# A change to a kernel

A Trainium2 kernel in raw Bass. Each change is traced through the code before it is run; then its result is given, and at the end why.

## The inputs

The reference program's inputs, by name, type and shape:

~~~text
L0_attn_x: float32 [8, 512, 128]
L0_attn_Wq: float32 [128, 128]
L0_attn_Wk: float32 [128, 128]
L0_attn_Wv: float32 [128, 128]
L0_attn_Wo: float32 [128, 128]
L0_attn_wA: float32 [128, 32]
L0_attn_wB: float32 [32, 128]
L0_attn_conv_w: float32 [128, 3]
L0_attn_beta_w: float32 [128, 16]
L0_attn_g_w: float32 [128, 16]
L0_attn_g_b: float32 [16]
L0_attn_qnorm_w: float32 [8]
L0_attn_knorm_w: float32 [8]
L0_ffn_keys: float32 [16, 128]
L0_ffn_w1: float32 [16, 512, 128]
L0_ffn_b1: float32 [16, 512]
L0_ffn_w2: float32 [16, 128, 512]
L0_ffn_b2: float32 [16, 128]
L0_ffn_rw: float32 [16, 128]
L0_ffn_rb: float32 [16]
L0_c: float32 [8, 128]
L0_wmod: float32 [128, 768]
L1_attn_W_in: float32 [128, 288]
L1_attn_w_conv: float32 [4, 1, 288]
L1_attn_b_conv: float32 [288]
L1_attn_theta: float32 [1, 1, 32, 4, 4]
L1_attn_decay_slopes: float32 [28]
L1_attn_anchor_slopes: float32 [4]
L1_attn_score_scale: float32 [32]
L1_attn_deriv_logits: float32 [3]
L1_attn_norm_scale: float32 [32]
L1_attn_W_re: float32 [16, 4]
L1_attn_W_im: float32 [16, 4]
L1_attn_W_out: float32 [128, 128]
L1_ffn_W_fc: float32 [512, 128]
L1_ffn_W_proj: float32 [128, 512]
L1_c: float32 [8, 128]
L1_wmod: float32 [128, 768]
~~~

## The kernel

This version passes the check below. Parts that the changes do not touch are left out, as marked.

~~~python
import itertools
import math
import numpy as np
import concourse.bass as bass
from concourse import mybir
from contextlib import ExitStack
F32, BF16 = mybir.dt.float32, mybir.dt.bfloat16
ACT, ALU, AX = mybir.ActivationFunctionType, mybir.AluOpType, mybir.AxisListType
B, T, D = 8, 512, 128
NT = T // 128
H, DH = 16, 8
G4 = 4
# ... lines 13 to 19 left out
CONST = {}
def const_columns():
    at = 0
    for name, width in (("ident", 128), ("block8", 128), ("gather", 8 * 128), ("spread", 8 * 128),
# ... lines 24 to 30 left out
NCONST = const_columns()
def constants():
# ... lines 33 to 38 left out
    put("ident", p == q)
# ... lines 40 to 62 left out
    def __init__(self, sem, times=1, rounds=None):
        self.sem, self.times, self.rounds = sem, times, rounds
# ... lines 65 to 164 left out
def warm(nc, out, square):
    while True:
        nc.tensor.matmul(out, square, square, start=True, stop=True, skip_group_check=True)
        yield
# ... lines 169 to 172 left out
def weave(order, **streams):
    for name in order:
        next(streams[name], None)
    for name, left in streams.items():
        if name != 'w':
            for _ in left:
                pass
def layer0_attention(nc, ps, xs, cst, wts, mods, dram, hrows, R):
    ctx = ExitStack()
    with ctx:
        def sb(name, shape, dt=F32):
            return ctx.enter_context(nc.sbuf_tensor("a_" + name, shape, dt))
# ... lines 185 to 193 left out
        def con(name):
            lo, hi = CONST[name]
            return cst[:, lo:hi]
# ... lines 197 to 246 left out
        on, oT, yg = Pt[:, 1, :], Pt[:, 2, :], Pt[:, 0, :]
# ... lines 248 to 304 left out
        V = RouteEvents(ev, phase.routes, phase.backs)
# ... lines 306 to 355 left out
        def _(po):
# ... lines 357 to 416 left out
            weave('', f=front(False))
            po.wait_ge(*setup_pool())
            next_phase(po, e_uU, e_uX, e_tS)
            weave(ORDER['po'], b=back(), f=front(True))
            for n in range(2, B):
                next_phase(po, e_uU, e_uX, e_tS, e_x, e_mulv)
                weave(ORDER_ROUTE['po'], b=back(), f=front(True), r=route_pool(nc, po, R, V, hrows))
# ... lines 424 to 430 left out
            weave(ORDER_END['po'], b=back(), r=itertools.chain(blanks(), route_pool(nc, po, R, V, hrows, pace=[e_max(8 + 2 * n) for n in range(16)])))
# ... lines 432 to 436 left out
        def _(act):
# ... lines 438 to 569 left out
            weave('', f=front(slice(0, 1), False))
            next_phase(act, e_tokc)
            weave(ORDER['act'], b=back(), f=front(slice(1, 2), True))
            for n in range(2, B):
                next_phase(act, e_tokc, e_oT)
                weave(ORDER_ROUTE['act'], b=back(), f=front(slice(n, n + 1), True),
                      r=route_scalar(nc, act, ps, mods, R, V, slice(n - 2, n - 1)))
            next_phase(act, e_tokc, e_oT)
            weave(ORDER_END['act'], b=back(), r=route_scalar(nc, act, ps, mods, R, V, slice(B - 2, B - 1)))
# ... lines 579 to 583 left out
        def _(ve):
            def constants():
                nc.vector.tensor_copy(identb[:, :], con("ident"))
# ... lines 587 to 892 left out
            weave('fff' + 'c' * 5, f=front(of_sample(0), False), c=constants())
            ve.wait_ge(*setup())
            next_phase(ve, e_mc)
            weave(ORDER_BEGIN['ve'], b=back(all_of(0), True), f=front(of_sample(1), True),
                  r=route_begin_vector(nc, ve, ps, R, V))
            for n in range(2, B):
                next_phase(ve, e_mc, e_end, *([V.into] if n >= 3 else [V.begun]))
                weave(ORDER_ROUTE['ve'], b=back(all_of(n - 1), True), f=front(of_sample(n), True, n - 1),
# ... lines 901 to 906 left out
            weave(ORDER_END['ve'], b=back(all_of(B - 1), False),
# ... lines 908 to 913 left out
        def _(pe):
            mm = nc.tensor.matmul
            def front(over_back, routing=False):
                pe.wait_ge(*e_xn())
                for t in range(NT):
                    last = nc.tensor.transpose(ps[:, 0, 128 * t:128 * t + 128], xn[:, t, :], con("ident"))
# ... lines 920 to 998 left out
                for t in range(NT):
                    last = nc.tensor.transpose(ps[:, 0, 128 * t:128 * t + 128], bw[:, 128 * t:128 * t + 128], con("ident"))
# ... lines 1001 to 1003 left out
                for t in range(NT):
                    last = nc.tensor.transpose(ps[:, 1, 128 * t:128 * t + 128], X2[:, 1, 128 * t:128 * t + 128], con("ident"))
# ... lines 1006 to 1025 left out
            def back():
                for t in range(NT):
                    last = nc.tensor.transpose(ps[:, 6, 128 * t:128 * t + 128], vf[:, 128 * t:128 * t + 128], con("ident"))
# ... lines 1029 to 1031 left out
                for n in range(1, NB):
                    yield
                    r = 7 - n
                    if n in (1, 2):
# ... lines 1036 to 1038 left out
                        for t in range(2):
                            for half in range(2):
                                last = nc.tensor.transpose(ps[:, 7, 256 * t + 128 * half:256 * t + 128 * half + 128],
                                                           Sd[:, half, 256 * (n - 1) + 128 * t:256 * (n - 1) + 128 * t + 128],
                                                           con("ident"))
# ... lines 1044 to 1132 left out
                for half in range(2):
                    for t in range(NT):
                        last = nc.tensor.transpose(ps[:, 5 + half, 128 * t:128 * t + 128],
                                                   Sdt[:, t, 128 * half:128 * half + 128], con("ident"))
# ... lines 1137 to 1191 left out
                def turned_sum(i):
                    yield
                    pe.wait_ge(*e_raw(i))
                    for g in range(G4):
                        mm(ps[:, 4 + i, 128 * g:128 * g + 128], raws[i][:, 128 * g:128 * g + 128], con("ident"),
                           start=g == 0, stop=False, skip_group_check=True)
                    pe.wait_ge(*e_far())
                    mm(ps[:, 4 + i, :].rearrange("p (h c) -> p h c", c=32)[:, :, 0:DH],
                       oi[:, 128 * i:128 * i + 128], con("ident"), start=False, stop=True,
# ... lines 1201 to 1216 left out
                for t in range(NT):
                    last = nc.tensor.transpose(ps[:, 4, 128 * t:128 * t + 128], on[:, 128 * t:128 * t + 128], con("ident"))
# ... lines 1219 to 1228 left out
            weave(ORDER_FIRST, f=front(False), w=warm(nc, ps[:, 7, 0:128], con("ident")))
            next_phase(pe, e_m)
            weave(ORDER_BEGIN['pe'], b=back(), f=front(True, False),
                  r=itertools.chain(wait_for(pe, gaps()["xT"]), route_begin_tensor(nc, pe, ps, R, V)))
            for n in range(2, B):
                next_phase(pe, e_tail)
                weave(ORDER_ROUTE['pe'], b=back(), f=front(True, True), r=route_tensor(nc, pe, ps, cst, R, V, gaps()))
            next_phase(pe, e_tail)
            weave(ORDER_END['pe'], b=back(), w=warm(nc, ps[:, 3, 0:128], con("ident")), r=route_tensor(nc, pe, ps, cst, R, V))
# ... lines 1238 to 1240 left out
PAGES = (B * T * TOPK + E * (PAGE - 1)) // PAGE
# ... lines 1242 to 1275 left out
        self.sem, self.times = sem, times
# ... lines 1277 to 1288 left out
class Routing:
    def __init__(self, nc, ctx):
        def sb(name, shape, dt=F32):
            return ctx.enter_context(nc.sbuf_tensor("r_" + name, shape, dt))
# ... lines 1293 to 1316 left out
        self.sem, self.at, self.names, self.rounds = sem, at, names, rounds
    def __call__(self, k=-1):
        return self.sem, self.names * self.rounds() + self.at[k]
class RouteEvents:
# ... lines 1321 to 1325 left out
    def __init__(self, ev, rounds=lambda: 0, loads=None):
# ... lines 1327 to 1333 left out
        by_tensor = steps(ev("route_tensor").sem, self.TENSOR)
# ... lines 1335 to 1366 left out
def route_pool(nc, po, R, V, hrows, filled=False, pace=()):
# ... lines 1368 to 1405 left out
def route_vector(nc, ve, xs, ps, R, V, tile, free=()):
# ... lines 1407 to 1450 left out
    nc.vector.tensor_tensor(R.rank, R.seq, R.const("before").unsqueeze(2).broadcast_to([128, NT, E]),
                            ALU.subtract).then_inc(V.rank.sem, 1)
# ... lines 1453 to 1516 left out
def route_tensor(nc, pe, ps, cst, R, V, gaps=None):
    mm = nc.tensor.matmul
    ident = cst[:, CONST["ident"][0]:CONST["ident"][1]]
# ... lines 1520 to 1524 left out
    for t in range(NT):
        last = nc.tensor.transpose(ps[:, 0, 128 * t:128 * t + 128], R.xn[:, t, :], ident)
# ... lines 1527 to 1529 left out
    gap("back")
    for t in range(NT):
        last = nc.tensor.transpose(ps[:, 1, 128 * t:128 * t + 128], R.hT[:, 128 * t:128 * t + 128], ident)
    last.then_inc(V.back.sem, 1)
    yield
    pe.wait_ge(*V.hsq())
    pe.wait_ge(*V.loaded())
    gap("log")
    for t in range(NT):
        tok = slice(128 * t, 128 * t + 128)
        out = ps[:, 2, E * t:E * t + E]
        mm(out, R.hT[:, tok], R.kr[:, :], start=True, stop=False, skip_group_check=True)
        last = mm(out, R.hsq[:, tok], R.const("minus"), start=False, stop=True, skip_group_check=True)
    last.then_inc(V.log.sem, 1)
    yield
    pe.wait_ge(*V.chosen())
    gap("count")
    by_expert = R.chosen.rearrange("p n e -> p e n")
    mm(ps[:, 0, 0:E * NT], R.const("ones"), by_expert, start=True, stop=True, skip_group_check=True)
    mm(ps[:, 0, E * NT:2 * E * NT], R.const("below"), by_expert, start=True, stop=True,
       skip_group_check=True).then_inc(V.count.sem, 1)
    yield
    pe.wait_ge(*V.share())
    pe.wait_ge(*V.htok(0))
    gap("turn")
    for t in range(NT):
        last = nc.tensor.transpose(ps[0:E, 1, 128 * t:128 * t + 128], R.share[:, t, :], ident)
    last.then_inc(V.turn.sem, 1)
    yield
    pe.wait_ge(*V.turned())
    gap("bias")
    for t in range(NT):
        last = mm(ps[:, 2, 128 * t:128 * t + 128], R.turned[:, 128 * t:128 * t + 128], R.b2, start=True, stop=True,
                  skip_group_check=True)
    last.then_inc(V.bias.sem, 1)
def layer0_experts(nc, dram, ps, xs, cst, mods, silu, G, hrows, yrows, early, R, ahead):
    ctx = ExitStack()
    with ctx:
        def sb(name, shape, dt=F32):
            return ctx.enter_context(nc.sbuf_tensor("b_" + name, shape, dt))
        def ev(name, n=1):
            return Event(ctx.enter_context(nc.semaphore("b_" + name)), n)
        NTT = B * NT
        I32 = mybir.dt.int32
        ident = cst[:, CONST["ident"][0]:CONST["ident"][1]]
        we, stage = sb("w", [128, E, WE]), sb("stage", [128, 3, WE])
        DEEP = 10
        hrow, hTp = sb("hrow", [128, DEEP, ROW]), sb("hTp", [128, 2, PAGE])
        hid, orow = sb("hid", [128, 2, NF, PAGE]), sb("orow", [128, DEEP, D])
        R.place(sb("flat", [128, ROUTE_FLAT])[:, :], sb("table", [128, ROUTE["rb"].stop])[:, :], sb("b2", [E, D])[:, :],
                sb("gate", [128, D])[:, :], sb("htok", [128, NT, TOPK, ROW]))
        V = RouteEvents(ev)
        load, need, pages, end = sb("load", [128, E]), sb("need", [128, E]), sb("pages", [128, E]), sb("end", [128, E])
        jump = sb("jump", [128, E])
        past = sb("past", [PAGE, 2, E])
        owner_f, owner = sb("owner_f", [PAGE, 2]), sb("owner", [PAGE, 2], I32)
        first_f, first = sb("first_f", [PAGE, 2]), sb("first", [PAGE, 2], I32)
        number, trash, target = sb("number", [PAGE, 2]), sb("trash", [128, PAGES]), sb("target", [128, DEEP], I32)
        def of_page(table, p):
            return table[p % PAGE:p % PAGE + 1, p // PAGE:p // PAGE + 1]
        e_target = ev("target", PAGES)
        e_number, e_loaded, e_early = ev("number", 32), ev("loaded", 16 * E), ev("early", 16 * len(early))
        e_need, e_past, e_owner, e_first = ev("need", 5), ev("past", 5), ev("owner"), ev("first")
        e_hrow = [ev(f"hrow{i}") for i in range(DEEP)]
        e_kept = [ev(f"kept{i}") for i in range(DEEP)]
        e_turn, e_turned, e_stage = ev("turn", PAGES), ev("turned", PAGES), ev("stage", PAGES)
        e_hid, e_gelu, e_out, e_row = ev("hid", PAGES), ev("gelu", PAGES), ev("out", PAGES), ev("orow", PAGES)
        block = ctx.enter_context(nc.Block())
        @block.sync
        def _(sp):
            route_load(sp, dram, R, V, B - 1)
            sp.dma_start(number[:, :], dram["number"]).then_inc(e_number.sem, 16)
            sp.dma_start(trash[:, :], dram["trash"]).then_inc(e_number.sem, 16)
            for e in range(E):
                sp.dma_start(we[:, e, :], dram["wexp"][:, e, :]).then_inc(e_loaded.sem, 16)
            for k in early:
                sp.dma_start(early[k], dram["s_" + k]).then_inc(e_early.sem, 16)
            sp.dma_start(ahead.wmod, dram["wmod"][:, 1, :]).then_inc(G.wmod.sem, 16)
            sp.wait_ge(*R.filled())
            sp.wait_ge(*e_first())
# ... lines 1610 to 1616 stand in the diff
                sp.wait_ge(e_kept[i].sem, 16 * len(range(i, PAGES, DEEP)))
            ahead.load(sp, yrows, 0)
        @block.gpsimd
        def _(po):
            for _ in route_pool(nc, po, R, V, hrows, filled=True):
                pass
            for p in range(PAGES):
                po.wait_ge(*e_row(p))
                po.wait_ge(*e_target(p))
                nc.gpsimd.indirect_dma_start(yrows, bass.IndirectOffsetOnAxis(target[:, p % DEEP:p % DEEP + 1], 0),
                                             orow[:, p % DEEP, :], None).then_inc(e_kept[p % DEEP].sem, 16)
            for i in range(DEEP):
                po.wait_ge(e_kept[i].sem, 16 * len(range(i, PAGES, DEEP)))
            po.wait_ge(*e_early())
        @block.scalar
        def _(act):
            for _ in route_scalar(nc, act, ps, mods, R, V, bass.ds(B - 1, 1)):
                pass
            for p in range(PAGES):
                act.wait_ge(*e_hid(p))
                if p >= 2:
                    act.wait_ge(*e_out(p - 2))
                for f in range(NF):
                    last = nc.scalar.activation(hid[:, p % 2, f, :], ps[:, p % 2, 128 * f:128 * f + 128], ACT.Gelu,
                                                bias=stage[:, p % 3, AT_B1 + f:AT_B1 + f + 1])
                last.then_inc(e_gelu.sem, 1)
        @block.vector
        def _(ve):
            def plan():
                ve.wait_ge(*V.next())
                nc.vector.tensor_tensor(load[:, :], R.free, R.const("region"), ALU.subtract).then_inc(e_need.sem, 1)
                yield
                ve.wait_ge(*e_need(0))
                nc.vector.tensor_scalar(need[:, :], load[:, :], (PAGE - 1) / 2, 1.0 / PAGE, ALU.add, ALU.mult).then_inc(e_need.sem, 1)
                yield
                ve.wait_ge(*e_need(1))
                nc.vector.tensor_scalar(pages[:, :], need[:, :], MAGIC, -MAGIC, ALU.add, ALU.add).then_inc(e_need.sem, 1)
                yield
                ve.wait_ge(*e_need(2))
                nc.vector.tensor_tensor_scan(end[:, :], R.const("ones")[:, 0:E], pages[:, :], 0.0, ALU.mult, ALU.add).then_inc(e_need.sem, 1)
                nc.vector.tensor_scalar(jump[:, :], pages[:, :], -float(PAGE), float(CAP), ALU.mult, ALU.add).then_inc(e_need.sem, 1)
                yield
                ve.wait_ge(*e_need())
                ve.wait_ge(*e_number())
                nc.vector.tensor_tensor(past[:, :, :], number[:, :].unsqueeze(2).broadcast_to([PAGE, 2, E]),
                                        end[:, :].unsqueeze(1).broadcast_to([PAGE, 2, E]), ALU.is_ge).then_inc(e_past.sem, 1)
                yield
                ve.wait_ge(*e_past(0))
                nc.vector.tensor_reduce(owner_f[:, :], past[:, :, :], AX.X, ALU.add).then_inc(e_past.sem, 1)
                yield
                ve.wait_ge(*e_past(1))
                nc.vector.tensor_scalar(owner_f[:, :], owner_f[:, :], E - 1.0, None, ALU.min).then_inc(e_past.sem, 1)
                nc.vector.tensor_tensor(past[:, :, :], past[:, :, :], jump[:, :].unsqueeze(1).broadcast_to([PAGE, 2, E]),
                                        ALU.mult).then_inc(e_past.sem, 1)
                yield
                ve.wait_ge(*e_past(2))
                nc.vector.tensor_copy(owner[:, :], owner_f[:, :]).then_inc(e_owner.sem, 1)
                yield
                ve.wait_ge(*e_past(3))
                nc.vector.tensor_reduce(first_f[:, :], past[:, :, :], AX.X, ALU.add).then_inc(e_past.sem, 1)
                yield
                ve.wait_ge(*e_past())
                nc.vector.scalar_tensor_tensor(first[:, :], number[:, :], float(PAGE), first_f[:, :], ALU.mult,
                                               ALU.add).then_inc(e_first.sem, 1)
            routing, planning = route_vector(nc, ve, xs, ps, R, V, lambda t: slice((B - 1) * NT + t, (B - 1) * NT + t + 1)), plan()
            weave(ROUTE_THEN_PLAN, r=routing, p=planning)
            ve.wait_ge(*V.into())
            ve.wait_ge(*e_owner())
            ve.wait_ge(*e_loaded())
            owners = [ve.value_load(of_page(owner, 0), min_val=0, max_val=E - 1)]
            def weights(p):
                if p >= 3:
                    ve.wait_ge(*e_out(p - 3))
                nc.vector.tensor_copy(stage[:, p % 3, :], we[:, bass.ds(owners.pop(), 1), :]).then_inc(e_stage.sem, 1)
                if p + 1 < PAGES:
                    owners.append(ve.value_load(of_page(owner, p + 1), min_val=0, max_val=E - 1))
            def constants():
                wz, wb = early["taps"], early["wbd"]
                ve.wait_ge(*e_early())
                nc.vector.tensor_copy(ahead.wide, silu[:, 1, :].unsqueeze(2).broadcast_to([128, B, 128])).then_inc(G.wide.sem, 1)
                for s in range(TAPS):
                    yield
                    nc.vector.tensor_tensor(wz[:, s, :], early["win"], wz[:, s, :], ALU.mult).then_inc(ahead.s_wz.sem, 1)
                yield
                nc.vector.tensor_tensor(ahead.col[:, 0:1], early["bcs"], early["sscale"], ALU.mult).then_inc(ahead.s_wz.sem, 1)
                nc.vector.tensor_scalar(ahead.col[:, 1:2], early["bcg"], -1.0, None, ALU.mult).then_inc(ahead.s_wz.sem, 1)
                nc.vector.tensor_scalar(ahead.th[:, :], early["theta"], 1.0 / (2.0 * np.pi), None, ALU.mult).then_inc(ahead.s_wz.sem, 1)
                for n in range(2 * M):
                    yield
                    nc.vector.tensor_scalar(wb[:, n % 2, n // 2, :], wb[:, n % 2, n // 2, :],
                                            early["ns"][:, (n % 2) * M + n // 2:(n % 2) * M + n // 2 + 1], None,
                                            ALU.mult).then_inc(ahead.s_wz.sem, 1)
            later = constants()
            weights(0)
            weights(1)
            for p in range(PAGES + 3):
                if p < PAGES:
                    ve.wait_ge(*e_turn(p))
# ... lines 1715 to 1720 stand in the diff
                if r >= 0:
                    ve.wait_ge(*e_out(r))
                    if r >= DEEP:
                        ve.wait_ge(e_kept[r % DEEP].sem, 16 * (r // DEEP))
                    nc.vector.tensor_scalar(orow[:, r % DEEP, :], ps[:, 4 + r % 2, 0:D], hrow[:, r % DEEP, D + 1:D + 2], None,
                                            ALU.mult).then_inc(e_row.sem, 1)
                if 2 <= p + 0 < PAGES:
                    weights(p)
                if p >= PAGES // 2:
                    next(later, None)
# ... lines 1731 to 1737 stand in the diff
                    pe.wait_ge(e_hrow[p % DEEP].sem, 16 * (p // DEEP + 1))
                    if p >= 2:
                        pe.wait_ge(*e_turned(p - 2))
                    nc.tensor.transpose(ps[:, 2 + p % 2, 0:PAGE], hrow[:, p % DEEP, 0:D], ident).then_inc(e_turn.sem, 1)
                q = p - 2
                if 0 <= q < PAGES:
                    pe.wait_ge(*e_turned(q))
                    pe.wait_ge(*e_stage(q))
                    if q >= 2:
                        pe.wait_ge(*e_gelu(q - 2))
                    for f in range(NF):
                        last = mm(ps[:, q % 2, 128 * f:128 * f + 128], stage[:, q % 3, 128 * f:128 * f + 128],
                                  hTp[:, q % 2, :], start=True, stop=True, skip_group_check=True)
                    last.then_inc(e_hid.sem, 1)
                r = p - 3
                if r >= 0:
                    pe.wait_ge(*e_gelu(r))
                    if r >= 2:
                        pe.wait_ge(*e_row(r - 2))
                    for f in range(NF):
                        last = mm(ps[:, 4 + r % 2, 0:D], hid[:, r % 2, f, :], stage[:, r % 3, F + D * f:F + D * f + D],
                                  start=f == 0, stop=f == NF - 1, skip_group_check=True)
                    last.then_inc(e_out.sem, 1)
            pe.wait_ge(*G.wide(1))
            pe.wait_ge(*G.wmod(1))
            pe.wait_ge(*e_row())
            for j in range(4):
                gate_rows(nc, ps[:, GATE_BANKS[j], :], ahead.wide, ahead.wmod, j).then_inc(G.rows.sem, 1)
def layouts_layer1(v):
    def bd(wt):
        out = np.zeros((KH, HD, M, KH, HD), np.float32)
        for k in range(KH):
            out[k, :, :, k, :] = wt.reshape(HD, M, HD)
        return out.reshape(128, M, 128)
    def wide(a):
        return np.concatenate([a[..., 0:2 * D], np.repeat(a[..., 2 * D:], HD, -1)], -1)
    def heads(a):
        return np.repeat(np.asarray(a, np.float32).reshape(KH, -1), HD, 0)
    ns = v["L1_attn_norm_scale"].reshape(2, HD, M)
    taps = wide(v["L1_attn_w_conv"][:, 0, :])
    bc = v["L1_attn_b_conv"].reshape(-1, 1)
    t = np.arange(T, dtype=np.float32)[None, :]
    anchors = v["L1_attn_anchor_slopes"].shape[0]
    pos = np.where(np.arange(KH)[:, None] < KH - anchors, T - 1 - t, t).astype(np.float32)
    return {"s_win": wide(v["L1_attn_W_in"]), "s_taps": np.tile(taps[None], (128, 1, 1)),
            "s_wbd": np.stack([bd(v["L1_attn_W_re"]), bd(v["L1_attn_W_im"])], 1),
            "s_ns": np.tile(ns.transpose(1, 0, 2).reshape(HD, 2 * M), (KH, 1)),
            "s_bcv": bc[0:D], "s_bcg": bc[D:2 * D], "s_bcs": heads(bc[2 * D:]),
            "s_theta": v["L1_attn_theta"].reshape(KH * HD, M), "s_pos": heads(pos),
            "s_slope": heads(np.concatenate([v["L1_attn_decay_slopes"], v["L1_attn_anchor_slopes"]])),
            "s_sscale": heads(v["L1_attn_score_scale"]),
            "s_deriv": np.tile(v["L1_attn_deriv_logits"].reshape(1, 3), (128, 1)),
            "s_wout": v["L1_attn_W_out"], "s_fc": v["L1_ffn_W_fc"].T,
            "s_proj": v["L1_ffn_W_proj"].T.reshape(NF, 128, D).transpose(1, 0, 2)}
MAGIC = 1.5 * 2.0 ** 23
TURN = 6.283185
STEPS, DECAY, THRESHOLD = 5, 0.9, 1.0
FOLD = 12
def layer1(nc, dram, ps, xs, cst, mods, G, out, yrows, wts, R, ahead):
    ctx = ExitStack()
    with ctx:
        def sb(name, shape, dt=F32):
            return ctx.enter_context(nc.sbuf_tensor("c_" + name, shape, dt))
        def ev(name, n=1):
            return Tally(nc.alloc_semaphore("c_" + name), n)
        def con(name):
            lo, hi = CONST[name]
            return cst[:, lo:hi]
        def tokens(ap):
            return ap.rearrange("p (t d) -> p t d", d=D)
        SCORE, VAL, GATE = slice(2 * D, 3 * D), slice(0, D), slice(D, 2 * D)
        XT, ZV, ZG, ZS, EVEN, SUM, MIX, ODD = range(8)
        stats, mv = sb("stats", [128, 2, NT, 6]), sb("mv", [128, 2, NT, 2])
        lnv, rstd, xn = sb("lnv", [128, 2, NT]), sb("rstd", [128, 2, NT]), sb("xn", [128, 2, NT, D])
        hT, wz = sb("hT", [128, 2, T]), wts["taps"]
        th, wb, sp0, der = ahead.th, wts["wbd"], sb("sp0", [128, 4]), sb("der", [128, 6])
        col, ones, timew = ahead.col, sb("ones", [128, T]), sb("timew", [128, T])
        wout, gate3 = sb("wout", [128, B, D]), sb("gate3", [128, B, D])
        sraw, sclip, prob, pw = sb("sraw", [128, T]), sb("sclip", [128, T]), sb("prob", [128, T]), sb("pw", [128, T])
        val, slope, curve, poly = sb("val", [128, T]), sb("lin", [128, T]), sb("curve", [128, T]), sb("poly", [128, T])
# ... lines 1818 to 1860 left out
        def _(po):
# ... lines 1862 to 1905 left out
            weave(ORDER_C["po"], k=scaled(), f=each(front), m=each(middle), s=each(spikes))
        @block.scalar
        def _(act):
# ... lines 1909 to 2045 left out
            weave(ORDER_C["act"], f=each(front), m=each(middle), b=each(back))
        @block.vector
        def _(ve):
# ... lines 2049 to 2204 left out
            weave(ORDER_C["ve"], g=each(gather), d=derived(), k=gates(), f=each(front), m=each(middle), b=each(back), s=each(spikes))
        @block.tensor
        def _(pe):
# ... lines 2208 to 2213 left out
            def front(b):
# ... lines 2215 to 2217 left out
                for t in range(NT):
                    last = nc.tensor.transpose(ps[:, XT, 128 * t:128 * t + 128], xn[:, 0, t, :], con("ident"))
# ... lines 2220 to 2252 left out
            def back(b):
# ... lines 2254 to 2266 left out
                for t in range(NT):
                    last = nc.tensor.transpose(ps[:, ODD, 128 * t:128 * t + 128], xn[:, 1, t, :], con("ident"))
# ... lines 2269 to 2288 left out
            weave(ORDER_C["pe"], w=warm(nc, ps[:, ZV, 0:128], con("ident")), f=each(front), m=each(middle), b=each(back))
INPUTS = {}
def prologue(nc, dram, ps, xs, cst, w, mods, silu, G):
    ctx = ExitStack()
    with ctx:
# ... lines 2294 to 2302 left out
        e_rest, e_kept = ev("rest", 16 * (2 + len(small))), ev("kept", 16 * 2)
        block = ctx.enter_context(nc.Block())
        @block.sync
        def _(sp):
# ... lines 2307 to 2309 left out
            sp.dma_start(cst[:, :], dram["const"]).then_inc(e_rest.sem, 16)
# ... lines 2311 to 2313 left out
            for i in range(2):
                sp.dma_start(dram[f"s_gate{i}"], gates[:, i, :, :]).then_inc(e_kept.sem, 16)
            sp.wait_ge(*e_kept())
# ... lines 2317 to 2358 left out
class Ahead:
    def __init__(self, nc, ctx):
        def sb(name, shape):
            return ctx.enter_context(nc.sbuf_tensor("d_" + name, shape, F32))
# ... lines 2363 to 2398 left out
def program(nc, dram, out, rows):
    ctx = ExitStack()
    with ctx:
        ps = ctx.enter_context(nc.psum_tensor("ps", [128, 8, 512], F32))
        xs = ctx.enter_context(nc.sbuf_tensor("xs", [128, B * NT, D], F32))
        cst = ctx.enter_context(nc.sbuf_tensor("cst", [128, NCONST], F32))
        mods = ctx.enter_context(nc.sbuf_tensor("mods", [128, 4, 2, B], F32))
        R = Routing(nc, ctx)
        silu = ctx.enter_context(nc.sbuf_tensor("silu", [128, 2, B], F32))
        G = Gates(nc)
        with ExitStack() as ctx_a:
            w = places(nc, ctx_a, dram, ATTENTION_WEIGHTS)
            prologue(nc, dram, ps, xs, cst, w, mods, silu, G)
            layer0_attention(nc, ps, xs, cst, w, mods, dram, rows[0], R)
        early = places(nc, ctx, dram, LAYER1_WEIGHTS)
        ahead = Ahead(nc, ctx)
        layer0_experts(nc, dram, ps, xs, cst, mods, silu, G, *rows, early, R, ahead)
        layer1(nc, dram, ps, xs, cst, mods, G, out, rows[1], early, R, ahead)
# ... lines 2417 to 2447 left out
~~~

## The check

Each version is built for the chip and then run in the instruction-level simulator with its race detector on. The run must end, and the outputs must be finite and agree with the reference within bounds. A version can fail by a data race, a semaphore race, a deadlock, NaN or inf, wrong values, a read of memory that it has not written, or a refusal by the build. The simulator fills memory that was never written with NaN and refuses most reads of bytes that still belong to an earlier tile.

## Change 1, to the kernel above

~~~diff
--- before.py
+++ after.py
@@ -1610,7 +1610,8 @@
             sp.wait_ge(*R.sent(B))
             for p in range(PAGES):
                 if p >= DEEP:
-                    sp.wait_ge(e_kept[p % DEEP].sem, 16 * (p // DEEP))
+                    sp.wait_ge(*e_row(p - DEEP))
+                    sp.wait_ge(*e_target(p - DEEP))
                 at = sp.value_load(of_page(first, p), min_val=0, max_val=ROWS - PAGE)
                 sp.dma_start(hrow[:, p % DEEP, :], hrows[bass.ds(at, PAGE), :]).then_inc(e_hrow[p % DEEP].sem, 16)
             for i in range(DEEP):
@@ -1715,6 +1716,8 @@
                     if p >= 2:
                         ve.wait_ge(*e_hid(p - 2))
                     nc.vector.tensor_copy(hTp[:, p % 2, :], ps[:, 2 + p % 2, 0:PAGE]).then_inc(e_turned.sem, 1)
+                    if p >= DEEP:
+                        ve.wait_ge(e_kept[p % DEEP].sem, 16 * (p // DEEP))
                     nc.vector.tensor_tensor(target[:, p % DEEP:p % DEEP + 1], hrow[:, p % DEEP, D:D + 1], trash[:, p:p + 1],
                                             ALU.min).then_inc(e_target.sem, 1)
                 r = p - 3
@@ -1731,7 +1734,7 @@
         @block.tensor
         def _(pe):
             mm = nc.tensor.matmul
-            weave('w' * 7 + 'rwww' * 7 + 'w' * 80, r=route_tensor(nc, pe, ps, cst, R, V), w=warm(nc, ps[:, 7, 0:128], ident))
+            weave('w' * 7 + 'rwww' * 7 + 'w' * 24, r=route_tensor(nc, pe, ps, cst, R, V), w=warm(nc, ps[:, 7, 0:128], ident))
             pe.wait_ge(*V.into())
             for p in range(PAGES + 3):
                 if p < PAGES:
~~~

### Trace

1. The hunks.
 - Sync loop: for `p >= DEEP`, the wait on `e_kept[p % DEEP]` becomes waits on `e_row(p - DEEP)` and `e_target(p - DEEP)`, ahead of the load into `hrow[:, p % DEEP, :]`.
 - Vector loop: for `p >= DEEP`, a wait on `e_kept[p % DEEP]` at `16 * (p // DEEP)` now precedes the write of `target[:, p % DEEP]`.
 - Tensor: the warm-up tail shrinks from 80 to 24 matmuls in PSUM bank 7.

2. Who reads an `hrow` slot? Three instructions are printed: the PE transpose of columns 0:D, the vector `ALU.min` reading column D, and the vector `orow` multiply reading column D+1. The indirect DMA reads only `orow` and `target`, so `e_kept` was a stronger condition than the `hrow` slot itself needs.

3. Load p=10, slot 0. The sync engine waits for `e_row(0)` and `e_target(0)`. The `orow` multiply of page 0 carries `.then_inc(e_row.sem, 1)`, and the `ALU.min` of page 0 carries `.then_inc(e_target.sem, 1)`, so both vector reads have completed. The transpose of page 0 increments `e_turn`, and the vector engine passed `e_turn(0)` before that `ALU.min`. All three reads are therefore ordered before the overwrite. For p=25, slot 5, the same holds with page 15. For the last page, PAGES-1, it holds with page PAGES-11.

4. Which protections rode on the removed wait? Formerly `e_kept` reached the vector engine through `hrow` load, `e_hrow`, transpose and `e_turn`, which also kept `target[:, p % DEEP]` from being rewritten under the scatter of page p-10. That chain is gone. The new line restores it: at p=10 the vector engine waits for `e_kept[0] >= 16`, and at p=25 for `e_kept[5] >= 32`. The scatter of page 0 is the first increment on `e_kept[0]`, and that of page 15 is the second on `e_kept[5]`. The full 16 means that the DMA has finished, as the Trainium skill's DMA page says, so its read of the offsets is over.

5. The `orow` slot: at r=10, reached at p=13, `ve.wait_ge(e_kept[r % DEEP].sem, 16 * (r // DEEP))` still stands, ahead of the write. It does not rely on the removed line.

6. Can two DMAs on one semaphore fill each other's count? On `e_kept[0]`, the scatter of page 10 needs `e_row(10)` and `e_target(10)`, both issued after the vector wait for 16, so page 0 supplies all 16. On `e_hrow[0]`, the load of page 10 follows `e_row(0)`. That follows `e_out(0)`, whose PE instructions stand after the PE's wait for `e_hrow[0] >= 16`. Neither count can be mixed. `e_row` and `e_target` are incremented only by the vector engine, which is strict FIFO.

7. Does the new vector wait close a cycle? At trip p=10 it needs scatter 0, hence `e_row(0)` from vector trip 3 and `e_target(0)` from trip 0, both earlier. The `e_turned` increment of trip 10 also stands ahead of the wait. Sync load 10 needs vector trip 3; that needs `e_out(0)` from PE trip 3, which needs loads 0 to 3, already issued. At p=25 the needs are vector trip 18 and loads up to 18. At the end, trips PAGES to PAGES+2 skip the new wait, and r runs to PAGES-1, so every scatter is released. No cycle appears.

8. Event indices: `e_row` is `ev("orow", PAGES)` and `e_target` is `ev("target", PAGES)`. The new argument p-DEEP is 0 at p=10, so it never turns negative. The body of `Event.__call__` is left out, but the Pool loop calls both with the same page index.

9. Could unordered scatters now overlap more in `yrows`? Scatter p follows `e_target(p)`, which follows completion of scatter p-10. At most ten remain in flight, as before. Target values come from the same expression.

10. The warm-up tail: the matmuls write `ps[:, 7, 0:128]` with `start=True` and signal nothing. `weave` drains stream `r` whatever the order string holds, so no routing step is lost. The page loop uses banks 0 to 5 and still begins after `pe.wait_ge(*V.into())`. Only clock warmth and timing change. The body of `gate_rows` is left out; nothing printed reads the warm-up product.

11. Weighing: no fault was found. The riskiest new access is the early refill of `hrow`, closed by the two waits on `e_row(p - DEEP)` and `e_target(p - DEEP)`. The next is the `target` rewrite, closed by the added vector wait on `e_kept`. The forecast is that the version passes.

Verdict before the run: it passes the check (chance of passing: 94 in 100).

### Result

The version passed the check.

## Why change 1 passed

A near version failed with a data race:

~~~text
RaceCondition: Single-core race (core 0)
WRITE(b_target) without proper synchronization with prior op READ(b_target) that updates b_kept0 to 16, but this WRITE only waited on b_kept0 >= 0.
Prior Instruction I-20253 :  PL DMACopy out=[dt.float32@rows_y_set:[[128, 34688], [1, 128]]] in=[dt.float32@b_orow_set:[[1280, 128], [1, 128]], dt.int32@b_target_set:[[10, 128], [1, 1]], R[Pool_last_index_20251]] queue=qPoolDynamic mode=Copy oob_is_err=True cce_op=AluOpType.bypass single_packet=False ant_dge_precooked=False  update:S[b_kept0]+=16
[cut]
~~~

From that version to this one:

~~~diff
--- before.py
+++ after.py
@@ -1717,4 +1717,6 @@
                         ve.wait_ge(*e_hid(p - 2))
                     nc.vector.tensor_copy(hTp[:, p % 2, :], ps[:, 2 + p % 2, 0:PAGE]).then_inc(e_turned.sem, 1)
+                    if p >= DEEP:
+                        ve.wait_ge(e_kept[p % DEEP].sem, 16 * (p // DEEP))
                     nc.vector.tensor_tensor(target[:, p % DEEP:p % DEEP + 1], hrow[:, p % DEEP, D:D + 1], trash[:, p:p + 1],
                                             ALU.min).then_inc(e_target.sem, 1)
~~~

The easiest thing to break was `target`, not `hrow`. In the passing kernel the sync engine waited for `e_kept[p % DEEP]` before refilling the `hrow` slot. That wait reached the vector engine through `e_hrow`, the transpose and `e_turn(p)`. It therefore also kept `target[:, p % DEEP:p % DEEP + 1]` from being rewritten while the scatter of page p-10 could still read its offsets.

The change refills on `e_row(p - DEEP)` and `e_target(p - DEEP)`. These cover the printed readers of `hrow`, but say nothing about the scatter. The added `ve.wait_ge(e_kept[p % DEEP].sem, 16 * (p // DEEP))` orders it directly: page 10 waits for 16 on `e_kept[0]`.

The near version differs by exactly those two added lines. Its message names a WRITE of `b_target` against the READ by `I-20253`, which updates `b_kept0` to 16, while the write had waited only for `b_kept0 >= 0`. The write is likely the `ALU.min` of page 10. The rule in the message is that this write must be ordered after the completion of the earlier read. The DMA page agrees that only the full increment marks completion.

`orow` keeps its own `e_kept` wait. No wait cycle forms, because scatter 0 needs only vector trips 0 and 3, both before trip 10.

The trace in hindsight. The forecast was right. Step 4 decided it: it found the protection that rode on the removed sync wait, named `target` as the exposed buffer, and closed it with the line whose absence produced the near version's message. Steps 3 to 7 recount correctly, including page 15 and count 32 for page 25 in slot 5, and the ten scatters of step 9. Steps 8 and 10 touched left-out bodies, `Event.__call__` and `gate_rows`; the pass in the simulator settles the event indexing and the bank 7 doubt for that check. Nothing was run on a chip.

To carry over. When a buffer-reuse wait is replaced by one on nearer readers, list every other buffer with the same slot index that the old wait protected through later engines, and check that each still waits for its asynchronous reader, such as a DMA that reads its offsets.
